# A change to a kernel

A Trainium2 kernel in raw Bass. Each change is traced through the code before it is run; then its result is given, and at the end why.

## The inputs

From the reference program:

~~~python
kernel_name = 'mk_seq_postln_d1_jaxref_r8_c8509b'
_drawn_inputs = setup_inputs
def setup_inputs(seed: int=0):
    np.random.seed(seed)
    _w = jnp.asarray
    def _L0_attn_setup():
        import jax, jax.numpy as jnp
        import numpy as np
        B, T, D, H = (2, 256, 128, 16)
        HD = D // H
        key = jax.random.key(seed)
        ks = jax.random.split(key, 9)
        w = lambda k, shp: jax.random.normal(k, shp, jnp.float32) * 0.02
        return {'x': jax.random.normal(ks[0], (B, T, D), jnp.float32), 'Wq': w(ks[1], (D, D)), 'bq': jnp.zeros((D,), jnp.float32), 'Wk': w(ks[2], (D, D)), 'bk': jnp.zeros((D,), jnp.float32), 'Wv': w(ks[3], (D, D)), 'bv': jnp.zeros((D,), jnp.float32), 'Wo': w(ks[4], (D, D)), 'bo': jnp.zeros((D,), jnp.float32), 'Wqs': w(ks[5], (3, HD)), 'bqs': jnp.zeros((3,), jnp.float32), 'Wks': w(ks[6], (3, HD)), 'bks': jnp.zeros((3,), jnp.float32), 'Wvs': w(ks[7], (3, HD)), 'bvs': jnp.zeros((3,), jnp.float32), 'temp': jnp.float32(1.0)}
    _L0_attn_in = _L0_attn_setup()
    def _L0_ffn_setup():
        import jax, jax.numpy as jnp
        import numpy as np
        HIDDEN = 128
        INTER = 512
        key = jax.random.key(seed)
        k1, k2, k3, k4, k5 = jax.random.split(key, 5)
        hidden_states = jax.random.normal(k1, (4, 256, HIDDEN), dtype=jnp.float32)
        W1 = jax.random.normal(k2, (HIDDEN, INTER), dtype=jnp.float32) * (1.0 / np.sqrt(HIDDEN))
        b1 = jax.random.normal(k3, (INTER,), dtype=jnp.float32) * 0.02
        W2 = jax.random.normal(k4, (INTER, HIDDEN), dtype=jnp.float32) * (1.0 / np.sqrt(INTER))
        b2 = jax.random.normal(k5, (HIDDEN,), dtype=jnp.float32) * 0.02
        return {'hidden_states': hidden_states, 'W1': W1, 'b1': b1, 'W2': W2, 'b2': b2}
    _L0_ffn_in = _L0_ffn_setup()
    _d = {'L0_attn_x': _L0_attn_in['x'], 'L0_attn_Wq': _L0_attn_in['Wq'], 'L0_attn_bq': _L0_attn_in['bq'], 'L0_attn_Wk': _L0_attn_in['Wk'], 'L0_attn_bk': _L0_attn_in['bk'], 'L0_attn_Wv': _L0_attn_in['Wv'], 'L0_attn_bv': _L0_attn_in['bv'], 'L0_attn_Wo': _L0_attn_in['Wo'], 'L0_attn_bo': _L0_attn_in['bo'], 'L0_attn_Wqs': _L0_attn_in['Wqs'], 'L0_attn_bqs': _L0_attn_in['bqs'], 'L0_attn_Wks': _L0_attn_in['Wks'], 'L0_attn_bks': _L0_attn_in['bks'], 'L0_attn_Wvs': _L0_attn_in['Wvs'], 'L0_attn_bvs': _L0_attn_in['bvs'], 'L0_attn_temp': _L0_attn_in['temp'], 'L0_ffn_W1': _L0_ffn_in['W1'], 'L0_ffn_b1': _L0_ffn_in['b1'], 'L0_ffn_W2': _L0_ffn_in['W2'], 'L0_ffn_b2': _L0_ffn_in['b2']}
    _x0 = _d['L0_attn_x']
    _d['L0_attn_x'] = jax.random.normal(jax.random.fold_in(jax.random.key(seed), 1), (4, 1024, 128), dtype=_x0.dtype)
    del _x0
    return _d
def setup_inputs(seed=0):
    import zlib
    import numpy as np
    out = dict(_drawn_inputs(seed))
    spreads = {'L0_attn_bq': (0.0, 0.8),
     'L0_attn_bk': (0.0, 0.8),
     'L0_attn_bv': (0.0, 0.387),
     'L0_attn_bo': (0.0, 0.1),
     'L0_attn_bqs': (0.0, 0.8),
     'L0_attn_bks': (0.0, 0.8),
     'L0_attn_bvs': (0.0, 0.8)}
    factors = {'L0_attn_Wq': 8.0,
     'L0_attn_Wk': 8.0,
     'L0_attn_Wv': 8.0,
     'L0_attn_Wqs': 8.0,
     'L0_attn_Wks': 8.0,
     'L0_attn_Wvs': 8.0,
     'L0_ffn_b1': 5.084,
     'L0_ffn_b2': 3.42}
    for name, (base, spread) in spreads.items():
        noise = np.random.default_rng([zlib.crc32(name.encode()), seed]).standard_normal(out[name].shape)
        drawn = base * np.exp(spread * noise) if base else spread * noise
        out[name] = jnp.asarray(drawn.astype(out[name].dtype))
    for name, factor in factors.items():
        out[name] = (out[name] * factor).astype(out[name].dtype)
    return out
~~~

## The kernel

This version passes the check below. Parts that the changes do not touch are left out, as marked.

~~~python
from contextlib import ExitStack
import numpy as np
import concourse.bass as bass
from concourse import mybir
F32 = mybir.dt.float32
BF16 = mybir.dt.bfloat16
ACT = mybir.ActivationFunctionType
ALU = mybir.AluOpType
AX_X = mybir.AxisListType.X
BATCH, TOK, D, H = 4, 1024, 128, 16
HD = D // H
INTER = 512
P = 128
HALF = TOK // 2
TILES = TOK // P
HT = HALF // P
GROUPS = 4
GH = H // GROUPS
UNITS = 2 * GROUPS
FC = INTER // P
KM = 6 * HD
KB = KM + 3
KS = KB + 3
FIRST_WARMING, WHILE_SPLIT, WARMING, KEEPING_WARM, WHILE_NORM = 8, 5, 10, 4, 8
C3 = 3 * H
CR = 64 + C3
VW = 32
EPS = 1e-5
TWO_ONES = float(np.array([0x3F803F80], np.uint32).view(np.float32)[0])
SCORE_RING, ROW_RING = 3, 2
_W = {}
# ... lines 32 to 38 left out
W_COLS = _at
W_FIRST = _W["wvT"][0]
COL = {"bq": 0, "bk": 1, "bv": 2, "bksAC": 3, "bvsBD": 4, "temp": 5, "sign": 6, "b1": 7}
COUNTS = {
# ... lines 43 to 50 left out
    "v": {"score": 1},
    "split": {"split": 1, "pool_step": 3},
    "split_first": {"split": 1, "dve_step": 3},
    "store_kb": {"kb_stored": 32},
    "stage_v": {"staged": 1},
    "max_split": {"max_split": 1, "pool_step": 3},
    "max_rows": {"turned": 1, "copied": 1, "max_stored": 16},
# ... lines 58 to 87 left out
NAMES = ("score", "row", "pv", "saved", "x", "split", "stored0", "stored1", "stored2", "stored3", "kb_stored", "loaded0", "loaded1", "loaded2", "loaded3",
         "staged", "max_split", "turned", "copied", "max_stored", "shift0", "shift1", "resid", "resid_bo", "ln_stats", "ln1", "x1_b2", "out",
         "out_stored", "recip", "o_tok", "crossed", "wo_added", "y_added", "rstd", "dve_step", "pool_step")
LOAD_DMAS, LOAD_KB_DMAS, SHIFT_DMAS, STORE_DMAS = 4, 2, 2, 6
KB_AT = 32
KB_ROWS = KB_AT + H
LEAD = 24
OPENING_STEPS = 10
HEAD_PAIRS = ((0, 2), (1, 3))
HEADS_ALONE = ((0, 1), (2, 3))
LAST_HEAD = HEAD_PAIRS[-1][-1]
PARTS = 2 * TILES
KQ = TOK // 4
PIECES, PT = 2, HT // 2
PIECE = PT * P
MOST = GROUPS - 1
PROBS_RING = 4
MAX_ROWS_AT = 11
MAX_AT = 16
def counts_of(job):
    kind, i = job[0], job[1]
    if kind == "store":
        return {f"stored{i}": 16 * STORE_DMAS}
    if kind == "load":
        return {f"loaded{i % GROUPS}": 16 * LOAD_DMAS}
    if kind == "load_kb":
        return {f"loaded{i % GROUPS}": 16 * LOAD_KB_DMAS}
    if kind == "max_rows":
        return COUNTS[kind] | {f"shift{i % 2}": 16 * SHIFT_DMAS}
    return COUNTS[kind]
def tail_jobs(half):
    jobs = {(0, 0): [("resid", half)], (0, 9): [("divide", half)], (1, 0): [("oT", half)], (1, 4): [("wo_staged", half)],
            (1, 6): [("wo_stats", half)], (1, 7): [("stats1", half)], (2, 0): [("x1T", half)],
            (3, 7): [("stats2", half)], (3, 13): [("store_out", half)]}
    for pair, at in enumerate((4, 6)):
        jobs[0, at] = [("norm_staged", (half, 2 * pair)), ("norm_staged", (half, 2 * pair + 1))]
    for n, at in enumerate((2, 4, 6, 8)):
        jobs[2, at] = [("ffn1", (half, n))]
    for t, at in enumerate((0, 2, 4, 6)):
        jobs[3, at] = [("ffn2_staged", (half, t))]
    return jobs
def closing_jobs():
    jobs = [("resid", 1), ("last_values", 0), ("last_saved", 0), ("norm_last", 0), ("last_saved", 1),
            ("norm_last", 1), ("oT_piece", 0), ("oT_piece", 1), ("wo_piece", 0), ("rstd", (0, 0)), ("wo_piece", 1),
            ("rstd", (0, 1)), ("x1_piece", 0), ("x1_piece", 1), ("warm", WHILE_NORM), ("x1T_piece", 0), ("warm", 2)]
    first = [(p, c) for p in range(PIECES) for c in range(FC)]
# ... lines 134 to 144 left out
PROJECT = {(0, 0): [("x_load", 0)],
           (1, 2): [("q", 0)], (1, 6): [("q", 1)], (1, 8): [("ac", 0)], (1, 9): [("split", 0)], (1, 12): [("ac", 1)],
           (2, 12): [("bd_staged", 0)], (2, 14): [("bd_staged", 1)], (3, 8): [("k", 0)], (3, 12): [("k", 1)], (3, 14): [("k", 2)],
           (4, 0): [("k", 3)], (4, 1): [("split", 1)], (4, 2): [("kbias", 0)], (4, 9): [("split", 2)],
           (4, 14): [("v", 0), ("store", 0), ("store_kb", 0)], (4, 15): [("store", 1)], (5, 2): [("v", 1)],
           (5, 4): [("store", 2)], (5, 6): [("store", 3)]}
PROJECT_FIRST = [("q", 0), ("q", 1), ("split_first", (0, 0)), ("ac", 0), ("ac", 1), ("bd", 0),
                 ("bd", 1), ("split_first", (0, 1)), ("k", 0), ("k", 1), ("k", 2), ("k", 3), ("kbias", 0), ("split_first", (1, 0)),
                 ("split_first", (1, 1)), ("split_first", (2, 0)), ("store", 0), ("store_kb", 0), ("load", 0),
                 ("load_kb", 0), ("store", 1), ("load", 1), ("load_kb", 1), ("store", 2), ("load", 2), ("load_kb", 2),
                 ("store", 3), ("load", 3), ("load_kb", 3), ("v", 0), ("v", 1), ("stage_v", 0), ("stage_v", 1), ("stage_v", 2),
                 ("stage_v", 3)]
class Step:
    def __init__(self, exp=None, heads=(), maxima=(), pv=None, finished=None, jobs=()):
        self.exp, self.heads, self.maxima, self.pv = exp, heads, list(maxima), pv
        self.finished, self.jobs = finished, list(jobs)
def max_tiles(first, last):
    return [(n // (2 * TILES), n % (2 * TILES) // GH, n % GH ^ 1) for n in range(first, last)]
def tiles_before(n, catching_up=False):
    due = n + LEAD
    return min(due, 2 * OPENING_STEPS + n + n // 2) if catching_up else due
def batch_steps(project_next, tail_before):
    steps = []
    for u in range(UNITS):
        for s in range(PARTS):
# ... lines 170 to 191 left out
                maxima = [tile for tile in maxima if tile[0] < UNITS]
            c, part = divmod(s, 2)
            any_before = tail_before or (u, c) != (0, 0)
            pv = divmod(u * TILES + c - 1, TILES) if part and any_before else None
            with_maxima = maxima or any(step.maxima and step.exp == (u, c) for step in steps)
            steps.append(Step((u, c), (HEAD_PAIRS if with_maxima else HEADS_ALONE)[part], maxima, pv, u - 1 if pv and c == 0 else None, jobs))
    return steps
def opening_steps():
    steps = [Step(jobs=[("weights", 0), ("x_load", 0)] + PROJECT_FIRST)]
    for step in range(OPENING_STEPS):
        chain = [("max_split", 0), ("warm", WHILE_SPLIT), ("max_rows", 0)] if step == TILES else []
        steps.append(Step(maxima=max_tiles(2 * step, 2 * step + 2), jobs=chain))
    steps[-1].jobs.append(("warm_on", WARMING))
    return steps
def closing_steps():
    return [Step(jobs=[job]) for job in closing_jobs()]
class Segment:
    def __init__(self, steps):
        self.steps = steps
        self.total = dict.fromkeys(NAMES, 0)
        self.number = {}
        for n, step in enumerate(steps):
            for hh in step.heads:
                self._count("score", ("exp", step.exp, hh))
            for tile in step.maxima:
                self._count("row", ("max", tile))
            if step.pv:
                self._count("pv", step.pv)
            if step.finished is not None:
                self._count("saved", step.finished)
            for job in step.jobs:
                for name, by in counts_of(job).items():
                    self._count(name, job, by)
    def _count(self, name, key, by=1):
        self.total[name] += by
        self.number[name, key] = self.total[name]
    def after(self, name, key):
        return self.base[name] + self.number.get((name, key), 0)
    def product(self, n):
        if ("pv", divmod(n, TILES)) in self.number:
            return self.after("pv", divmod(n, TILES))
        return self.base["pv"] - (-2 - n) if ("pv", (-1, TILES - 1)) in self.number else 0
def build(nc, x, x_t, w, out):
    opening = Segment(opening_steps())
    first = Segment(batch_steps(True, False))
# ... lines 237 to 240 left out
    def start_of(segment, i=0):
        before = {opening: [], first: [opening], middle: [opening, first], last: [opening, first] + [middle] * loops,
                  closing: [opening, first] + [middle] * loops + [last]}[segment]
        base = {n: sum(s.total[n] for s in before) for n in NAMES}
        if segment is middle:
            base = {n: i * middle.total[n] + base[n] if middle.total[n] else base[n] for n in NAMES}
        segment.base = base
        segment.opening, segment.closing = segment is opening, segment is closing
        segment.batch = {opening: -1, first: 0, middle: i + 1, last: BATCH - 1, closing: BATCH}[segment]
    def program(eng, emit):
        for segment in (opening, first):
            start_of(segment)
            emit(segment)
        for i in range(loops):
            start_of(middle, i)
            emit(middle)
        for segment in (last, closing):
            start_of(segment)
            emit(segment)
    def wait(eng, sem, count):
        if not isinstance(count, int) or count > 0:
            eng.wait_ge(sem, count)
    def last_of_group(i):
        return (GROUPS + i if i >= 0 else -1, TILES - 1)
    def alone(eng):
        eng.nop(nofuse=True)
    with ExitStack() as ctx:
        def sb(name, shape, dt):
            return ctx.enter_context(nc.sbuf_tensor(name, shape, dt))
# ... lines 270 to 272 left out
        ident_b = sb("ident_b", [P, P], BF16)
        w_ac = sb("w_ac", [P, 2 * CR], F32)
        b_ac = sb("b_ac", [P, 2], F32)
        wqs_s = sb("wqs_s", [P, P], F32)
        bqs_s = sb("bqs_s", [P, H], F32)
# ... lines 278 to 282 left out
        val = [sb("q_val", [P, TOK], F32), sb("k_val", [P, TOK], F32), sb("kb_val", [KB_ROWS, HALF], F32)]
        parts = [sb("q_parts", [P, 3, TOK], BF16), sb("k_parts", [P, 3, TOK], BF16), sb("kb_parts", [KB_ROWS, 3, HALF], BF16)]
        rest = sb("rest", [P, TOK], F32)
        v_next = sb("v_next", [P, TILES, D], F32)
        v_cur = sb("v_cur", [P, TILES, H, VW], F32)
        q_op = sb("q_op", [P, H // 2, TOK], BF16)
        k_op = sb("k_op", [P, H // 2, TOK], BF16)
        probs = sb("probs", [P, PROBS_RING, GH, HALF], F32)
        neg_max = sb("neg_max", [P, 2, GH, HT], F32)
        max_parts = sb("max_parts", [P, GH, VW], BF16)
# ... lines 293 to 307 left out
        minus_half = sb("minus_half", [P, HT], F32)
# ... lines 309 to 313 left out
        row_bank = [ctx.enter_context(nc.psum_tensor(f"row_bank{i}", [P, TOK], F32)) for i in range(ROW_RING)]
        score_bank = [ctx.enter_context(nc.psum_tensor(f"score_bank{i}", [P, HALF], F32)) for i in range(SCORE_RING)]
        pv_bank = ctx.enter_context(nc.psum_tensor("pv_bank", [P, HALF], F32))
        stacked = [nc.dram_tensor(f"stacked_{n}", (P, 6, TOK), BF16, kind="Internal").ap() for n in "qk"]
        stacked_kb = nc.dram_tensor("stacked_kb", (H, 3, TOK), BF16, kind="Internal").ap()
        stacked_max = nc.dram_tensor("stacked_max", (2, GH * VW, P), BF16, kind="Internal").ap()
        S = {n: ctx.enter_context(nc.semaphore(n)) for n in
             ("w_first", "w_rest", "zeros_ready", "cleared", "v_zeroed", "prepared", "score_filled", "score_read", "row_filled", "row_read",
              "pv_done", "attn_saved", "x_loaded", "parts_split", "group0_stored", "group1_stored",
              "group2_stored", "group3_stored", "kb_stored", "group0_loaded", "group1_loaded",
              "group2_loaded", "group3_loaded", "values_staged", "max_split", "max_turned", "max_copied", "max_stored", "shift0_loaded",
              "shift1_loaded", "resid_loaded", "resid_biased", "ln_stats", "rstd_ready", "ln1_done", "x1_biased", "out_ready", "out_stored",
              "sums_inverted", "o_divided", "last_pv", "last_saved", "crossed", "wo_added", "y_added", "dve_step", "pool_step")}
        group_stored = [S[f"group{g}_stored"] for g in range(GROUPS)]
        group_loaded = [S[f"group{g}_loaded"] for g in range(GROUPS)]
        shift_loaded = [S["shift0_loaded"], S["shift1_loaded"]]
        def W(name, a=0, n=None, rows=slice(0, P)):
            at, width = _W[name]
            return wt[rows, at + a:at + (width if n is None else a + n)]
        def col(name, i=0, rows=slice(0, P)):
            return W("cols", COL[name] + i, 1, rows)
        def half_of(t, h):
            return t[:, h * HALF:(h + 1) * HALF]
        def by_tile(bank):
            return bank.rearrange("p (t d) -> p t d", d=D)
        def piece_of(t, p):
            return t[:, p * PIECE:(p + 1) * PIECE]
        def tiles_of(t, p):
            return t[:, p * PT:(p + 1) * PT]
        def apart(bank):
            return bank.rearrange("p (b c) -> p b c", c=HALF)[:, :, 0:D]
        def head_rows(hh):
            return 64 * (hh % 2), hh // 2
        block = ctx.enter_context(nc.Block())
        @block.tensor
        def _(pe):
            def emit(seg):
                def score_slot(key):
                    n = seg.number["score", key] - 1
                    wait(pe, S["score_read"], seg.base["score"] + max(n - SCORE_RING + 1, 0))
                    return score_bank[n % SCORE_RING]
                def row_slot(key):
                    n = seg.number["row", key] - 1
                    wait(pe, S["row_read"], seg.base["row"] + max(n - ROW_RING + 1, 0))
                    return row_bank[n % ROW_RING]
                def scores(u, c, hh):
                    r, pair = head_rows(hh)
                    qh, g = divmod(u, GROUPS)
                    bank = score_slot(("exp", (u, c), hh))
                    rows = slice(r, r + KS)
                    nc.tensor.matmul(bank[:], k_op[rows, 2 * g + pair, c * P:(c + 1) * P],
                                     q_op[rows, 2 * g + pair, qh * HALF:(qh + 1) * HALF],
                                     start=True, stop=True).then_inc(S["score_filled"], 1)
                def max_pass(tiles):
                    for tile in tiles:
# ... lines 369 to 371 left out
                        if t == 0 and hh == 1:
                            wait(pe, group_loaded[g], seg.after(f"loaded{g}", ("load_kb", g)) if unit >= UNITS
                                 or unit < 2 else seg.after(f"loaded{g}", ("load_kb", g - GROUPS)))
                        bank = row_slot(("max", tile))
                        q0 = qh * HALF + t * P
                        for kh in range(2):
                            mm = nc.tensor.matmul(half_of(bank, kh), q_op[r:r + KB, 2 * g + pair, q0:q0 + P],
                                                  half_of(k_op[r:r + KB, 2 * g + pair], kh), start=True, stop=True)
                            if kh:
                                mm.then_inc(S["row_filled"], 1)
                            yield
                def values(u, c):
                    g = u % GROUPS
                    wait(pe, S["score_read"], seg.after("score", ("exp", (u, c), LAST_HEAD)))
                    if c == 0:
                        wait(pe, S["attn_saved"], seg.after("saved", u - 1))
                        if u < GROUPS:
                            wait(pe, S["values_staged"], seg.after("staged", ("stage_v", u - GROUPS)))
                    if c == MAX_ROWS_AT // 2:
                        wait(pe, S["max_copied"], seg.after("copied", ("max_rows", u + 1)))
                    for hh in range(GH):
                        mm = nc.tensor.matmul(pv_bank[VW * hh:VW * (hh + 1), :], v_cur[:, c, GH * g + hh, :],
                                              probs[:, c % PROBS_RING, hh, :], start=(c == 0),
                                              stop=(c in (MAX_ROWS_AT // 2 - 1, TILES - 1)), skip_group_check=True)
                    mm.then_inc(S["pv_done"], 1)
                def job(kind, i):
                    if kind == "weights":
                        pe.wait_ge(S["w_first"], 16)
# ... lines 400 to 421 left out
                    elif kind == "k":
                        if seg.opening:
                            wait(pe, S["row_read"], seg.after("row", ("bd", i // 2)))
                        else:
                            wait(pe, S["crossed"], seg.after("crossed", ("bd_staged", i // 2)))
                        if seg.opening and i == 0:
                            pe.wait_ge(S["prepared"], 6)
                        bank = score_slot((kind, i))
                        cols = slice(KQ * i, KQ * (i + 1))
                        nc.tensor.matmul(bank[:, 0:KQ], W("wkT"), xT[:, cols], start=True, stop=False)
# ... lines 432 to 464 left out
                            mm = nc.tensor.transpose(bank[:, g, :], attn[:, 1, g, i * P:(i + 1) * P], W("ident"))
# ... lines 466 to 471 left out
                            mm = nc.tensor.transpose(bank[:, n, :], attn[:, 1, MOST, at:at + P], W("ident"))
# ... lines 473 to 478 left out
                            mm = nc.tensor.transpose(bank[:, g, :], attn[:, half, g, t * P:(t + 1) * P], W("ident"))
# ... lines 480 to 489 left out
                            mm = nc.tensor.transpose(bank[:, t * P:(t + 1) * P], o_tok[:, t, :], W("ident"))
# ... lines 491 to 495 left out
                            mm = nc.tensor.transpose(bank[:, n * P:(n + 1) * P], o_tok[:, i * PT + n, :], W("ident"))
# ... lines 497 to 508 left out
                            mm = nc.tensor.transpose(bank[:, n * P:(n + 1) * P], x1[:, i * PT + n, :], W("ident"))
# ... lines 510 to 539 left out
                            mm = nc.tensor.transpose(bank[:, t * P:(t + 1) * P], x1[:, t, :], W("ident"))
# ... lines 541 to 555 left out
                for step in seg.steps:
# ... lines 557 to 564 left out
                            next(rows, None)
                    for _ in rows:
                        pass
                    if step.pv:
                        values(*step.pv)
                    for kind, i in step.jobs:
                        job(kind, i)
            pe.wait_ge(S["zeros_ready"], 1)
# ... lines 573 to 578 left out
                def filled(key):
                    n = seg.number["score", key] - 1
                    wait(act, S["score_filled"], seg.base["score"] + n + 1)
                    return score_bank[n % SCORE_RING]
# ... lines 583 to 651 left out
                        nc.scalar.activation(wo_raw[:], by_tile(bank), ACT.Identity).then_inc(S["score_read"], 1)
# ... lines 653 to 685 left out
        def _(dve):
            done = [0]
            def emit(seg):
                done[0] = 0
                def then(ins):
                    done[0] += 1
                    ins.then_inc(S["dve_step"], 1)
                    dve.wait_ge(S["dve_step"], seg.base["dve_step"] + done[0])
                def filled(key):
                    n = seg.number["row", key] - 1
                    wait(dve, S["row_filled"], seg.base["row"] + n + 1)
                    return row_bank[n % ROW_RING]
                def statistics(tiles):
                    for t in tiles:
                        last = nc.vector.bn_stats(stats[:, t, :], pre_ln[:, t, :])
                    return last
                def mean_and_variance(left):
                    then(statistics(range(HT - left, HT)))
                    alone(dve)
                    for t in range(HT):
                        last = nc.vector.bn_aggr(mean_var[:, t, :], stats[:, t, :])
                    last.then_inc(S["ln_stats"], 1)
                def piece_statistics(p):
                    then(statistics(range(p * PT, (p + 1) * PT)))
                    for t in range(p * PT, (p + 1) * PT):
                        last = nc.vector.bn_aggr(mean_var[:, t, :], stats[:, t, :])
                    then(last)
                    nc.vector.tensor_scalar(tiles_of(rstd, p), tiles_of(mean_var, p)[:, :, 1], EPS, None,
                                            ALU.add).then_inc(S["ln_stats"], 1)
                def normalise_piece(to, p):
                    for t in range(p * PT, (p + 1) * PT):
                        last = nc.vector.tensor_scalar(to[:, t, :], pre_ln[:, t, :], mean_var[:, t, 0:1],
                                                       rstd[:, t:t + 1], ALU.subtract, ALU.mult)
                    return last
                def job(kind, i):
# ... lines 721 to 726 left out
                    elif kind == "split_first":
# ... lines 728 to 731 left out
                        source = (("q", half), ("k", 2 * half + 1), ("kbias", 0))[which]
                        dve.wait_ge(S["score_read"], seg.after("score", source))
                        wait(dve, S["parts_split"], seg.after("split", (kind, i)) - 1)
                        then(nc.vector.tensor_copy(part[:, 0, :], v))
                        then(nc.vector.tensor_tensor(r, v, part[:, 0, :], ALU.subtract))
                        then(nc.vector.tensor_copy(part[:, 1, :], r))
                        nc.vector.tensor_tensor(part[:, 2, :], r, part[:, 1, :],
                                                ALU.subtract).then_inc(S["parts_split"], 1)
                    elif kind == "divide":
                        dve.wait_ge(S["score_read"], seg.after("score", ("norm_staged", (i, HT - 1))))
                        nc.vector.reciprocal(recip[:], o_raw[:, :, :, HD]).then_inc(S["sums_inverted"], 1)
                    elif kind == "wo_stats":
                        dve.wait_ge(S["wo_added"], seg.after("wo_added", ("wo_staged", i)))
                        statistics(range(HT // 2))
                    elif kind == "ffn2_staged":
                        half, t = i
                        if t:
                            dve.wait_ge(S["y_added"], seg.after("y_added", (kind, (half, t - 1))))
                            statistics([t - 1])
                    elif kind in ("norm_most", "norm_last"):
# ... lines 752 to 789 left out
                    elif kind == "stats2":
                        dve.wait_ge(S["y_added"], seg.after("y_added", ("ffn2_staged", (i, HT - 1))))
                        mean_and_variance(1)
                for step in seg.steps:
# ... lines 794 to 799 left out
                    for kind, i in step.jobs:
                        job(kind, i)
            nc.vector.memset(zeros[:].bitcast(F32), 0.0).then_inc(S["zeros_ready"], 1)
            nc.vector.memset(val[2][:], 0.0).then_inc(S["prepared"], 1)
            dve.wait_ge(S["w_first"], 16)
            nc.vector.tensor_scalar(bq_t[:], col("bq"), col("temp"), None, ALU.mult).then_inc(S["prepared"], 1)
            nc.vector.tensor_copy(ident_b[:], W("ident")).then_inc(S["prepared"], 1)
            nc.vector.memset(k_op[:].rearrange("p a t -> p (a t)").bitcast(F32), TWO_ONES).then_inc(S["cleared"], 1)
            dve.wait_ge(S["w_rest"], 16)
            nc.vector.tensor_scalar(wqs_s[0:CR], W("wqs", rows=slice(0, CR)), col("sign", rows=slice(0, CR)), None,
                                    ALU.mult).then_inc(S["prepared"], 1)
            nc.vector.tensor_scalar(bqs_s[0:CR], W("bqs", rows=slice(0, CR)), col("sign", rows=slice(0, CR)),
                                    col("temp", rows=slice(0, CR)), ALU.mult, ALU.mult).then_inc(S["prepared"], 1)
            nc.vector.memset(minus_half[:], -0.5).then_inc(S["prepared"], 1)
            nc.vector.memset(max_parts[:].rearrange("p h w -> p (h w)").bitcast(F32), 0.0).then_inc(S["prepared"], 1)
            program(dve, emit)
        @block.gpsimd
        def _(pool):
            def emit(seg):
                done = [0]
                def then(ins):
                    done[0] += 1
                    ins.then_inc(S["pool_step"], 1)
                    pool.wait_ge(S["pool_step"], seg.base["pool_step"] + done[0])
                    alone(pool)
                def normalise(to, key):
                    pool.wait_ge(S["ln_stats"], seg.after("ln_stats", key))
                    alone(pool)
                    then(nc.gpsimd.tensor_scalar(rstd[:], mean_var[:, :, 1], EPS, None, ALU.add))
                    then(nc.gpsimd.tensor_tensor(rstd[:], rstd[:], minus_half[:], ALU.pow))
                    for t in range(HT):
                        last = nc.gpsimd.tensor_scalar(to[:, t, :], pre_ln[:, t, :], mean_var[:, t, 0:1],
                                                       rstd[:, t:t + 1], ALU.subtract, ALU.mult)
                    return last
                def job(kind, i):
                    if kind == "split":
                        rows = KB_ROWS if i == 2 else P
                        v, part, r = val[i], parts[i], rest[0:rows, 0:HALF if i == 2 else TOK]
                        pool.wait_ge(S["score_read"], seg.after("score", (("q", 1), ("k", 3), ("kbias", 0))[i]))
                        alone(pool)
                        for g in range(GROUPS):
                            wait(pool, group_stored[g], seg.base[f"stored{g}"])
                            alone(pool)
                        wait(pool, S["kb_stored"], seg.base["kb_stored"])
# ... lines 844 to 846 left out
                        then(nc.gpsimd.tensor_copy(part[0:rows, 1, :], r))
                        nc.gpsimd.tensor_tensor(part[0:rows, 2, :], r, part[0:rows, 1, :],
                                                ALU.subtract).then_inc(S["parts_split"], 1)
                    elif kind == "max_split":
                        buf = i % 2
                        tile = ("max", (i, HT - 1, GH - 2))
                        pool.wait_ge(S["row_read"], seg.after("row", tile))
# ... lines 854 to 858 left out
                        then(nc.gpsimd.tensor_copy(part[1], r[:, 0]))
                        nc.gpsimd.tensor_tensor(part[2], r[:, 0], part[1], ALU.subtract).then_inc(S["max_split"], 1)
                    elif kind == "stage_v":
                        pool.wait_ge(S["score_read"], seg.after("score", ("v", 1 if i >= 0 else -1)))
                        if not seg.opening:
                            pool.wait_ge(S["pv_done"], seg.after("pv", last_of_group(i)))
# ... lines 865 to 936 left out
        def _(sp):
            def batch_rows(t, b, half=None):
                rows = t[bass.ds(b, 1)].rearrange("b (t p) d -> p (b t) d", p=P)
                return rows if half is None else rows[:, half * HT:(half + 1) * HT, :]
            def emit(seg):
                def job(kind, i):
# ... lines 943 to 951 left out
                    elif kind == "store":
                        wait(sp, group_loaded[i], seg.after(f"loaded{i}", ("load_kb", i - GROUPS)))
                        alone(sp)
                        rows = slice(GH * HD * i, GH * HD * (i + 1))
                        for op in range(2):
                            split = ("split_first", (op, 1)) if seg.opening else ("split", op)
                            sp.wait_ge(S["parts_split"], seg.after("split", split))
                            alone(sp)
                            for n, slots in ((0, slice(0, 3)), (1, slice(3, 5)), (2, slice(5, 6))):
# ... lines 961 to 963 left out
                                else:
                                    part = parts[1][rows, 0:width, :]
                                sp.dma_start(stacked[op][rows, slots, :], part).then_inc(group_stored[i], 16)
                    elif kind == "store_kb":
                        sp.wait_ge(S["parts_split"], seg.after("split", ("split_first", (2, 0)) if seg.opening
                                                               else ("split", 2)))
                        alone(sp)
# ... lines 971 to 976 left out
                    elif kind == "load":
                        g = i % GROUPS
                        sp.wait_ge(group_stored[g], seg.after(f"stored{g}", ("store", i)))
                        alone(sp)
                        if not seg.opening:
                            sp.wait_ge(S["pv_done"], seg.after("pv", last_of_group(i)))
                        for j in range(2):
                            heads = slice(GH * g + j, GH * (g + 1), 2)
                            pairs = slice(2 * g, 2 * g + 2)
                            for op, src in ((q_op, stacked[0]), (k_op, stacked[1])):
                                by_head = src.rearrange("(h d) s t -> h (d s) t", d=HD)
                                sp.dma_start(op[64 * j:64 * j + KM, pairs, :],
                                             by_head[heads].rearrange("h r t -> r h t"))\
                                    .then_inc(group_loaded[g], 16)
                    elif kind == "load_kb":
                        sp.wait_ge(S["kb_stored"], seg.after("kb_stored", ("store_kb", min(i, 0))))
                        alone(sp)
                        g = i % GROUPS
                        for j in range(2):
                            heads = slice(GH * g + j, GH * (g + 1), 2)
                            sp.dma_start(k_op[64 * j + KM:64 * j + KB, 2 * g:2 * g + 2, :],
                                         stacked_kb[heads].rearrange("h r t -> r h t")).then_inc(group_loaded[g], 16)
                    elif kind == "max_rows":
                        sp.wait_ge(S["max_copied"], seg.after("copied", (kind, i)))
                        sp.dma_start(stacked_max[i % 2], max_row[:]).then_inc(S["max_stored"], 16)
                        sp.wait_ge(S["max_stored"], seg.after("max_stored", (kind, i)))
                        qh, g = divmod(i % UNITS, GROUPS)
                        by_row = stacked_max[i % 2].rearrange("(a j w) q -> a j w q", a=2, j=2)[:, :, MAX_AT:MAX_AT + 3 * HT]\
# ... lines 1005 to 1035 left out
    bks, bvs, bqs = (np.asarray(i["L0_attn_" + n], f) for n in ("bks", "bvs", "bqs"))
    get = lambda n: np.asarray(i["L0_attn_" + n], f)
    w = np.zeros((P, W_COLS), f)
    def put(name, a, at=0):
        a = np.atleast_2d(a)
        w[0:a.shape[0], _W[name][0] + at:_W[name][0] + at + a.shape[1]] = a
# ... lines 1042 to 1064 left out
def kernel(**inputs):
    import concourse.bacc as bacc
    from concourse.bass_utils import run_bass_kernel_spmd
    nc = bacc.Bacc("TRN2", target_bir_lowering=False, num_devices=1)
    x_in = np.ascontiguousarray(inputs["L0_attn_x"])
    arrays = {"x": x_in, "x_t": np.ascontiguousarray(x_in.transpose(0, 2, 1)), "weights": pack(inputs)}
    x, x_t, w = (nc.dram_tensor(n, a.shape, F32, kind="ExternalInput").ap() for n, a in arrays.items())
    out = nc.dram_tensor("out", (BATCH, TOK, D), F32, kind="ExternalOutput").ap()
    build(nc, x, x_t, w, out)
    return run_bass_kernel_spmd(nc, [arrays], core_ids=[0]).results[0]["out"]
~~~

## The check

Each version is built for the chip and then run in the instruction-level simulator with its race detector on. The run must end, and the outputs must be finite and agree with the reference within bounds. A version can fail by a data race, a semaphore race, a deadlock, NaN or inf, wrong values, a read of memory that it has not written, or a refusal by the build. The simulator fills memory that was never written with NaN and refuses most reads of bytes that still belong to an earlier tile. The race detector takes semaphore waits and drains, with what follows from them, as order. Queue order serves between TensorE's matmuls and transposes, except in the row-tile case below; on another engine it does not order a compute instruction's write after an earlier compute instruction's read, whatever the distance. It also counts as data races, when nothing orders them, two engines on one PSUM bank and 32-partition quadrant, reads included; two matmuls from different row tiles of one tiling mode into one bank and quadrant; and two Pool instructions in which different Q7 cores both read or both write the same 16 partitions, the cores being counted from each operand's start partition. A wait on an engine's compute instruction covers its earlier compute instructions. Most reads of SBUF or PSUM bytes last written under another tensor's name are refused, padding included.

## Change 1, to the kernel above

~~~diff
--- before.py
+++ after.py
@@ -21,7 +21,7 @@
 KM = 6 * HD
 KB = KM + 3
 KS = KB + 3
-FIRST_WARMING, WHILE_SPLIT, WARMING, KEEPING_WARM, WHILE_NORM = 8, 5, 10, 4, 8
+FIRST_WARMING, WHILE_SPLIT, WARMING, KEEPING_WARM, WHILE_NORM = 8, 3, 10, 4, 8
 C3 = 3 * H
 CR = 64 + C3
 VW = 32
@@ -51,6 +51,12 @@
     "v": {"score": 1},
     "split": {"split": 1, "pool_step": 3},
     "split_first": {"split": 1, "dve_step": 3},
+    "split_late": {"split": 1, "pool_step": 3},
+    "prepare": {},
+    "prepare_late": {},
+    "store_part": {"stored0": 16 * 3},
+    "load_part": {"loaded0": 16 * 2},
+    "load_late": {},
     "store_kb": {"kb_stored": 32},
     "stage_v": {"staged": 1},
     "max_split": {"max_split": 1, "pool_step": 3},
@@ -93,6 +99,7 @@
 KB_ROWS = KB_AT + H
 LEAD = 24
 OPENING_STEPS = 10
+BEFORE_SPLIT = {5: 3, 6: 4, 7: 5}
 HEAD_PAIRS = ((0, 2), (1, 3))
 HEADS_ALONE = ((0, 1), (2, 3))
 LAST_HEAD = HEAD_PAIRS[-1][-1]
@@ -104,6 +111,7 @@
 PROBS_RING = 4
 MAX_ROWS_AT = 11
 MAX_AT = 16
+HALVED = {0: (4, 5, 6, 7), 1: (5, 7), 2: (5,), 3: (5,), 4: (4, 5, 6), 5: (3, 4, 6, 7), 6: (5, 6, 7), 7: (4, 5, 6, 7)}
 def counts_of(job):
     kind, i = job[0], job[1]
     if kind == "store":
@@ -148,16 +156,18 @@
            (4, 0): [("k", 3)], (4, 1): [("split", 1)], (4, 2): [("kbias", 0)], (4, 9): [("split", 2)],
            (4, 14): [("v", 0), ("store", 0), ("store_kb", 0)], (4, 15): [("store", 1)], (5, 2): [("v", 1)],
            (5, 4): [("store", 2)], (5, 6): [("store", 3)]}
-PROJECT_FIRST = [("q", 0), ("q", 1), ("split_first", (0, 0)), ("ac", 0), ("ac", 1), ("bd", 0),
-                 ("bd", 1), ("split_first", (0, 1)), ("k", 0), ("k", 1), ("k", 2), ("k", 3), ("kbias", 0), ("split_first", (1, 0)),
-                 ("split_first", (1, 1)), ("split_first", (2, 0)), ("store", 0), ("store_kb", 0), ("load", 0),
-                 ("load_kb", 0), ("store", 1), ("load", 1), ("load_kb", 1), ("store", 2), ("load", 2), ("load_kb", 2),
-                 ("store", 3), ("load", 3), ("load_kb", 3), ("v", 0), ("v", 1), ("stage_v", 0), ("stage_v", 1), ("stage_v", 2),
-                 ("stage_v", 3)]
+PROJECT_FIRST = [("q", 0), ("ac", 0), ("split_first", (0, 0)), ("prepare", 0), ("bd", 0), ("ac", 1), ("bd", 1), ("k", 0),
+                 ("k", 1), ("k", 2), ("k", 3), ("kbias", 0), ("split_first", (1, 0)), ("split_first", (1, 1)),
+                 ("split_first", (2, 0)), ("prepare_late", 0), ("q", 1), ("split_late", 0), ("store_part", (0, 0)),
+                 ("load_part", (0, 0)), ("store_part", (1, 0)), ("store_part", (1, 1)), ("store_kb", 0), ("load_part", (1, None)),
+                 ("load_kb", 0), ("store_part", (0, 1)), ("store", 1), ("load_late", 0), ("load", 1), ("load_kb", 1),
+                 ("store", 2), ("load", 2), ("load_kb", 2), ("store", 3), ("load", 3), ("load_kb", 3), ("v", 0), ("v", 1),
+                 ("stage_v", 0), ("stage_v", 1), ("stage_v", 2), ("stage_v", 3)]
 class Step:
-    def __init__(self, exp=None, heads=(), maxima=(), pv=None, finished=None, jobs=()):
+    def __init__(self, exp=None, heads=(), maxima=(), pv=None, finished=None, jobs=(), pv_first=None, tokens=(0, HALF)):
         self.exp, self.heads, self.maxima, self.pv = exp, heads, list(maxima), pv
         self.finished, self.jobs = finished, list(jobs)
+        self.pv_first, self.tokens = pv_first, tokens
 def max_tiles(first, last):
     return [(n // (2 * TILES), n % (2 * TILES) // GH, n % GH ^ 1) for n in range(first, last)]
 def tiles_before(n, catching_up=False):
@@ -192,14 +202,20 @@
                 maxima = [tile for tile in maxima if tile[0] < UNITS]
             c, part = divmod(s, 2)
             any_before = tail_before or (u, c) != (0, 0)
-            pv = divmod(u * TILES + c - 1, TILES) if part and any_before else None
+            product = divmod(u * TILES + c - 1, TILES) if any_before else None
+            halved = product and c in HALVED[u]
+            pv = product if part else None
+            pv_first = product if halved and not part else None
             with_maxima = maxima or any(step.maxima and step.exp == (u, c) for step in steps)
-            steps.append(Step((u, c), (HEAD_PAIRS if with_maxima else HEADS_ALONE)[part], maxima, pv, u - 1 if pv and c == 0 else None, jobs))
+            steps.append(Step((u, c), (HEAD_PAIRS if with_maxima else HEADS_ALONE)[part], maxima, pv, u - 1 if pv and c == 0 else None, jobs,
+                              pv_first, (HALF // 2, HALF) if halved else (0, HALF)))
     return steps
 def opening_steps():
     steps = [Step(jobs=[("weights", 0), ("x_load", 0)] + PROJECT_FIRST)]
     for step in range(OPENING_STEPS):
         chain = [("max_split", 0), ("warm", WHILE_SPLIT), ("max_rows", 0)] if step == TILES else []
+        if step in BEFORE_SPLIT:
+            chain = [("warm", BEFORE_SPLIT[step])]
         steps.append(Step(maxima=max_tiles(2 * step, 2 * step + 2), jobs=chain))
     steps[-1].jobs.append(("warm_on", WARMING))
     return steps
@@ -321,7 +337,7 @@
              ("w_first", "w_rest", "zeros_ready", "cleared", "v_zeroed", "prepared", "score_filled", "score_read", "row_filled", "row_read",
               "pv_done", "attn_saved", "x_loaded", "parts_split", "group0_stored", "group1_stored",
               "group2_stored", "group3_stored", "kb_stored", "group0_loaded", "group1_loaded",
-              "group2_loaded", "group3_loaded", "values_staged", "max_split", "max_turned", "max_copied", "max_stored", "shift0_loaded",
+              "group2_loaded", "group3_loaded", "late_loaded", "values_staged", "max_split", "max_turned", "max_copied", "max_stored", "shift0_loaded",
               "shift1_loaded", "resid_loaded", "resid_biased", "ln_stats", "rstd_ready", "ln1_done", "x1_biased", "out_ready", "out_stored",
               "sums_inverted", "o_divided", "last_pv", "last_saved", "crossed", "wo_added", "y_added", "dve_step", "pool_step")}
         group_stored = [S[f"group{g}_stored"] for g in range(GROUPS)]
@@ -372,6 +388,8 @@
                         if t == 0 and hh == 1:
                             wait(pe, group_loaded[g], seg.after(f"loaded{g}", ("load_kb", g)) if unit >= UNITS
                                  or unit < 2 else seg.after(f"loaded{g}", ("load_kb", g - GROUPS)))
+                            if unit == GROUPS and seg is first:
+                                pe.wait_ge(S["late_loaded"], 32)
                         bank = row_slot(("max", tile))
                         q0 = qh * HALF + t * P
                         for kh in range(2):
@@ -380,8 +398,7 @@
                             if kh:
                                 mm.then_inc(S["row_filled"], 1)
                             yield
-                def values(u, c):
-                    g = u % GROUPS
+                def values_ready(u, c):
                     wait(pe, S["score_read"], seg.after("score", ("exp", (u, c), LAST_HEAD)))
                     if c == 0:
                         wait(pe, S["attn_saved"], seg.after("saved", u - 1))
@@ -389,11 +406,13 @@
                             wait(pe, S["values_staged"], seg.after("staged", ("stage_v", u - GROUPS)))
                     if c == MAX_ROWS_AT // 2:
                         wait(pe, S["max_copied"], seg.after("copied", ("max_rows", u + 1)))
+                def values(u, c, tokens):
+                    g = u % GROUPS
                     for hh in range(GH):
-                        mm = nc.tensor.matmul(pv_bank[VW * hh:VW * (hh + 1), :], v_cur[:, c, GH * g + hh, :],
-                                              probs[:, c % PROBS_RING, hh, :], start=(c == 0),
+                        mm = nc.tensor.matmul(pv_bank[VW * hh:VW * (hh + 1), tokens], v_cur[:, c, GH * g + hh, :],
+                                              probs[:, c % PROBS_RING, hh, tokens], start=(c == 0),
                                               stop=(c in (MAX_ROWS_AT // 2 - 1, TILES - 1)), skip_group_check=True)
-                    mm.then_inc(S["pv_done"], 1)
+                    return mm
                 def job(kind, i):
                     if kind == "weights":
                         pe.wait_ge(S["w_first"], 16)
@@ -425,7 +444,7 @@
                         else:
                             wait(pe, S["crossed"], seg.after("crossed", ("bd_staged", i // 2)))
                         if seg.opening and i == 0:
-                            pe.wait_ge(S["prepared"], 6)
+                            pe.wait_ge(S["prepared"], 4)
                         bank = score_slot((kind, i))
                         cols = slice(KQ * i, KQ * (i + 1))
                         nc.tensor.matmul(bank[:, 0:KQ], W("wkT"), xT[:, cols], start=True, stop=False)
@@ -565,8 +584,13 @@
                             next(rows, None)
                     for _ in rows:
                         pass
+                    if step.pv_first:
+                        values_ready(*step.pv_first)
+                        values(*step.pv_first, slice(0, step.tokens[0]))
                     if step.pv:
-                        values(*step.pv)
+                        if step.tokens[0] == 0:
+                            values_ready(*step.pv)
+                        values(*step.pv, slice(*step.tokens)).then_inc(S["pv_done"], 1)
                     for kind, i in step.jobs:
                         job(kind, i)
             pe.wait_ge(S["zeros_ready"], 1)
@@ -737,6 +761,18 @@
                         then(nc.vector.tensor_copy(part[:, 1, :], r))
                         nc.vector.tensor_tensor(part[:, 2, :], r, part[:, 1, :],
                                                 ALU.subtract).then_inc(S["parts_split"], 1)
+                    elif kind == "prepare":
+                        dve.wait_ge(S["w_rest"], 16)
+                        signs = col("sign", rows=slice(0, CR))
+                        nc.vector.tensor_scalar(wqs_s[0:CR], W("wqs", rows=slice(0, CR)), signs, None,
+                                                ALU.mult).then_inc(S["prepared"], 1)
+                        nc.vector.tensor_scalar(bqs_s[0:CR], W("bqs", rows=slice(0, CR)), signs,
+                                                col("temp", rows=slice(0, CR)), ALU.mult, ALU.mult).then_inc(S["prepared"], 1)
+                    elif kind == "prepare_late":
+                        nc.vector.memset(minus_half[:], -0.5).then_inc(S["prepared"], 1)
+                        nc.vector.memset(max_parts[:].rearrange("p h w -> p (h w)").bitcast(F32), 0.0)\
+                            .then_inc(S["prepared"], 1)
+                        nc.vector.tensor_copy(ident_b[:], W("ident")).then_inc(S["prepared"], 1)
                     elif kind == "divide":
                         dve.wait_ge(S["score_read"], seg.after("score", ("norm_staged", (i, HT - 1))))
                         nc.vector.reciprocal(recip[:], o_raw[:, :, :, HD]).then_inc(S["sums_inverted"], 1)
@@ -801,17 +837,9 @@
                         job(kind, i)
             nc.vector.memset(zeros[:].bitcast(F32), 0.0).then_inc(S["zeros_ready"], 1)
             nc.vector.memset(val[2][:], 0.0).then_inc(S["prepared"], 1)
+            nc.vector.memset(k_op[:].rearrange("p a t -> p (a t)").bitcast(F32), TWO_ONES).then_inc(S["cleared"], 1)
             dve.wait_ge(S["w_first"], 16)
             nc.vector.tensor_scalar(bq_t[:], col("bq"), col("temp"), None, ALU.mult).then_inc(S["prepared"], 1)
-            nc.vector.tensor_copy(ident_b[:], W("ident")).then_inc(S["prepared"], 1)
-            nc.vector.memset(k_op[:].rearrange("p a t -> p (a t)").bitcast(F32), TWO_ONES).then_inc(S["cleared"], 1)
-            dve.wait_ge(S["w_rest"], 16)
-            nc.vector.tensor_scalar(wqs_s[0:CR], W("wqs", rows=slice(0, CR)), col("sign", rows=slice(0, CR)), None,
-                                    ALU.mult).then_inc(S["prepared"], 1)
-            nc.vector.tensor_scalar(bqs_s[0:CR], W("bqs", rows=slice(0, CR)), col("sign", rows=slice(0, CR)),
-                                    col("temp", rows=slice(0, CR)), ALU.mult, ALU.mult).then_inc(S["prepared"], 1)
-            nc.vector.memset(minus_half[:], -0.5).then_inc(S["prepared"], 1)
-            nc.vector.memset(max_parts[:].rearrange("p h w -> p (h w)").bitcast(F32), 0.0).then_inc(S["prepared"], 1)
             program(dve, emit)
         @block.gpsimd
         def _(pool):
@@ -847,6 +875,17 @@
                         then(nc.gpsimd.tensor_copy(part[0:rows, 1, :], r))
                         nc.gpsimd.tensor_tensor(part[0:rows, 2, :], r, part[0:rows, 1, :],
                                                 ALU.subtract).then_inc(S["parts_split"], 1)
+                    elif kind == "split_late":
+                        v, r = half_of(val[0], 1), half_of(rest, 1)
+                        part = [parts[0][:, n, HALF:TOK] for n in range(3)]
+                        pool.wait_ge(S["score_read"], seg.after("score", ("q", 1)))
+                        alone(pool)
+                        pool.wait_ge(S["parts_split"], seg.after("split", ("split_first", (2, 0))))
+                        alone(pool)
+                        then(nc.gpsimd.tensor_copy(part[0], v))
+                        then(nc.gpsimd.tensor_tensor(r, v, part[0], ALU.subtract))
+                        then(nc.gpsimd.tensor_copy(part[1], r))
+                        nc.gpsimd.tensor_tensor(part[2], r, part[1], ALU.subtract).then_inc(S["parts_split"], 1)
                     elif kind == "max_split":
                         buf = i % 2
                         tile = ("max", (i, HT - 1, GH - 2))
@@ -952,9 +991,12 @@
                     elif kind == "store":
                         wait(sp, group_loaded[i], seg.after(f"loaded{i}", ("load_kb", i - GROUPS)))
                         alone(sp)
+                        if i == 0 and seg is first:
+                            sp.wait_ge(S["late_loaded"], 32)
+                            alone(sp)
                         rows = slice(GH * HD * i, GH * HD * (i + 1))
                         for op in range(2):
-                            split = ("split_first", (op, 1)) if seg.opening else ("split", op)
+                            split = (("split_late", 0), ("split_first", (1, 1)))[op] if seg.opening else ("split", op)
                             sp.wait_ge(S["parts_split"], seg.after("split", split))
                             alone(sp)
                             for n, slots in ((0, slice(0, 3)), (1, slice(3, 5)), (2, slice(5, 6))):
@@ -988,6 +1030,31 @@
                                 sp.dma_start(op[64 * j:64 * j + KM, pairs, :],
                                              by_head[heads].rearrange("h r t -> r h t"))\
                                     .then_inc(group_loaded[g], 16)
+                    elif kind == "store_part":
+                        op, half = i
+                        split = ("split_late", 0) if i == (0, 1) else ("split_first", i)
+                        sp.wait_ge(S["parts_split"], seg.after("split", split))
+                        alone(sp)
+                        for n, slots in ((0, slice(0, 3)), (1, slice(3, 5)), (2, slice(5, 6))):
+                            width = slots.stop - slots.start
+                            if op == 0:
+                                part = half_of(parts[0][0:GH * HD, n, :], half).unsqueeze(1)\
+                                    .broadcast_to([GH * HD, width, HALF])
+                            else:
+                                part = parts[1][0:GH * HD, 0:width, half * HALF:(half + 1) * HALF]
+                            sp.dma_start(stacked[op][0:GH * HD, slots, half * HALF:(half + 1) * HALF], part)\
+                                .then_inc(group_stored[0], 16)
+                    elif kind in ("load_part", "load_late"):
+                        op, half = i if kind == "load_part" else (0, 1)
+                        to = group_loaded[0] if kind == "load_part" else S["late_loaded"]
+                        tokens = slice(0, TOK) if op else slice(half * HALF, (half + 1) * HALF)
+                        sp.wait_ge(group_stored[0], seg.after("stored0", ("store_part", (op, 1 if op else half))))
+                        alone(sp)
+                        by_head = stacked[op].rearrange("(h d) s t -> h (d s) t", d=HD)
+                        for j in range(2):
+                            sp.dma_start((q_op, k_op)[op][64 * j:64 * j + KM, 0:2, tokens],
+                                         by_head[j:GH:2, :, tokens].rearrange("h r t -> r h t"))\
+                                .then_inc(to, 16)
                     elif kind == "load_kb":
                         sp.wait_ge(S["kb_stored"], seg.after("kb_stored", ("store_kb", min(i, 0))))
                         alone(sp)
~~~

### Trace

1. Hunks in order.
   - `WHILE_SPLIT` 5→3.
   - New `COUNTS` rows.
   - `BEFORE_SPLIT` adds warm jobs at opening steps 5, 6, 7.
   - `HALVED` is a table of (u, c).
   - `PROJECT_FIRST` is reordered: group 0 goes by parts and q's second half goes last.
   - `Step` and `batch_steps` gain `pv_first` and `tokens`.
   - New semaphore `late_loaded`.
   - PE: a `late_loaded` wait in `max_pass`, `values` split in two, `prepared` 6→4.
   - DVE: the setup moves into `prepare` and `prepare_late`.
   - Pool: `split_late`.
   - SP: `store_part`, `load_part`, `load_late`, and a guard in `store`.

2. Do the halved products keep PSUM accumulation right? `start=(c == 0)`, and by the Trainium skill's PSUM page a `first_mm` matmul clears the bits of the whole bank × quadrant. Two started halves would lose the first half at the next product. The product issued at step c is c-1, so a started half needs c = 1 in `HALVED`. The smallest entry is 3 (u=5), giving product 2. Every halved matmul therefore has start False and adds to bits set by the full-width product 0. For u=0: c=4 part 0 does product 3 on columns 0:256, part 1 does 256:512. Together they cover each column once.

3. Are the waits of the halved products kept? Part 0 calls `values_ready(*step.pv_first)`. Part 1 has `tokens[0]` = 256 and skips it, but PE already waited in the step before. Product 3 needs the exps of (u,3) up to `LAST_HEAD` = 3; head 3 is in part 1 of both head orders, one step earlier, so ACT owes it before anything of part 0. An unhalved step has tokens (0, 512), calls `values_ready` and runs full width, as before.
   - `pv_done` rises once, on the second half. Completion in PE order covers the first, so reuse of `probs[:, c % 4]` by a wait on `pv_done` stays covered.
   - `_count("pv", step.pv)` is still once per product.

4. Product 5 waits for `max_copied`, and stop is set at c = 4. With c=6 halved (u = 0, 4, 5, 6, 7) this wait comes at part 0 of c=6, which is s=12. `MAX_ROWS_AT` = 11 suggests that the job is at s=11, in the step before; its placement line is left out. PE would then issue the turning before this wait, and the copy would need nothing from s=12. No cycle shows. Product 4, halved at c=5, finishes at part 1, and `values(...)` precedes `step.jobs`, so the turning still follows both halves.
   - Does anything else call `values` with two arguments? `last_values` is in left-out lines; it has its own semaphore `last_pv`, and its body cannot be read.

5. Counts of group 0. `stored0`: (0,0) 48, (1,0) 96, (1,1) 144, (0,1) 192. SP issue order gives:
   - `load_part (0,0)` waits for 48 with only three DMAs issued.
   - `load_part (1, None)` asks for key (1,1) = 144 with nine issued.
   - `load_late` takes (0,1) = 192 with all twelve issued.

   Each wait is for everything issued so far, so no later DMA's partial increments can fill it, the hazard the Trainium skill's DMA page names. `loaded0`: 32, 64, then `load_kb` 96, equal to the old 64+32. PE's first tile of group 0 waits for 96.

6. Shapes. `rows` for group 0 is 0:32. `half_of(parts[0][0:32, n, :], half)` is [32,512], broadcast to [32,width,512], and the destination is [32,width,512]. For k, `parts[1][0:32, 0:width, half]` keeps the slot scheme. `by_head[j:4:2, :, tokens]` is [2,48,512 or 1024], turned to r h t against `[64j:64j+48, 0:2, tokens]`. With half None, op is 1 and the slice of None is never evaluated.

7. Who writes q_op columns 512:1024 of group 0 before they are read? Opening maxima are 20 tiles: unit 0 and the first four of unit 1, so qh=0, columns below 512. Unit 4 is the first with g=0, qh=1. Its first tile is (t=0, hh=0^1=1), where `unit == GROUPS and seg is first` waits for 32. Lead 24 puts unit 4 in `first`, and its exps come later on PE. Groups 1 to 3 get whole loads, after `store` has waited for `split_late`. `load_late` writes columns disjoint from what PE reads meanwhile.

8. Is the late read of `stacked[0]` safe from the next store? In `first`, `store` 0 waits for `late_loaded` 32 before writing. The next load of q_op by SP follows that. Middle segments need no guard, since the value stays at 32.

9. `parts_split`: (0,0)=1, (1,0)=2, (1,1)=3, (2,0)=4, `split_late`=5. The old total was 5 as well. Pool waits for 4 before it increments, so DVE and Pool increments cannot swap, and Pool's use of `rest` follows all DVE use. It also waits for `score_read` of ("q",1), covering `val[0]`. Three `then` calls match `pool_step` 3, and DVE's four splits give 12. The operands are in SBUF, legal for Pool.

10. `prepared`. Order is now val[2]=1, bq_t=2, wqs_s=3, bqs_s=4, minus_half=5, max_parts=6, ident_b=7. PE's wait for 4 covers wqs_s and bqs_s. The old 6 also covered ident_b; does its use still have an order? `max_split` waits for `row_read`, which DVE raises for maxima after `prepare_late` in its program; a wait on an engine's compute instruction covers its earlier compute instructions. Pool's `max_split` increment then leads to the turning, and PE itself waits for `row_read` in `row_slot`. The same chain covers max_parts and minus_half. ACT's and other `prepared` waits are left out.
    - `prepare` waits only for `w_rest`, after a split that needs q0. PE's q0 and ac0 come before the wait in k, so no cycle appears.

11. Clearing of k_op. DVE's memset precedes `split_first`, and the k load follows stores that waited for `parts_split`. The initialiser of q_op, and any SP wait on `cleared`, is left out; the earlier q load leans on it.

12. Slots follow the job list on every engine: q0, ac, k, kbias, q1 through the score ring. `k` still waits for bd through `row_read`. ("warm", 3) now occurs twice in the opening, at steps 5 and 8, and would share a number if warm counted a ring slot; the warm row and job are left out.

13. The riskiest new access is the late half of q_op. It is closed by `pe.wait_ge(S["late_loaded"], 32)` for the reader and by the SP wait in `store` for the stacked rows. The PSUM halving is closed by `HALVED` having no entry 1. What remains is in unseen lines, among them `cleared`, other `prepared` waits, warm's count, `last_values`. The printed lines point to a pass.

Verdict before the run: it passes the check (chance of passing: 82 in 100).

### Result

The version passed the check.

## Why change 1 passed

A near version failed with a semaphore race:

~~~text
SemaphoreRace: SP (I-13592) increments semaphore 119:group0_loaded from 96 to 112 and is not ordered after PE (I-112)'s wait for it >= 96, which can be met by SP (I-13572) (incremented it to 80), SP (I-13573) (incremented it to 96) and also by SP (I-13573) (incremented it to 96) and this update: on hardware the wait may pass after either.
~~~

From that version to this one (the hunks that bear on the fault; 2 others are left out):

~~~diff
--- before.py
+++ after.py
@@ -160,5 +161,5 @@
                  ("split_first", (2, 0)), ("prepare_late", 0), ("q", 1), ("split_late", 0), ("store_part", (0, 0)),
                  ("load_part", (0, 0)), ("store_part", (1, 0)), ("store_part", (1, 1)), ("store_kb", 0), ("load_part", (1, None)),
-                 ("load_kb", 0), ("store_part", (0, 1)), ("store", 1), ("load_part", (0, 1)), ("load", 1), ("load_kb", 1),
+                 ("load_kb", 0), ("store_part", (0, 1)), ("store", 1), ("load_late", 0), ("load", 1), ("load_kb", 1),
                  ("store", 2), ("load", 2), ("load_kb", 2), ("store", 3), ("load", 3), ("load_kb", 3), ("v", 0), ("v", 1),
                  ("stage_v", 0), ("stage_v", 1), ("stage_v", 2), ("stage_v", 3)]
@@ -388,4 +389,6 @@
                             wait(pe, group_loaded[g], seg.after(f"loaded{g}", ("load_kb", g)) if unit >= UNITS
                                  or unit < 2 else seg.after(f"loaded{g}", ("load_kb", g - GROUPS)))
+                            if unit == GROUPS and seg is first:
+                                pe.wait_ge(S["late_loaded"], 32)
                         bank = row_slot(("max", tile))
                         q0 = qh * HALF + t * P
@@ -989,4 +992,7 @@
                         wait(sp, group_loaded[i], seg.after(f"loaded{i}", ("load_kb", i - GROUPS)))
                         alone(sp)
+                        if i == 0 and seg is first:
+                            sp.wait_ge(S["late_loaded"], 32)
+                            alone(sp)
                         rows = slice(GH * HD * i, GH * HD * (i + 1))
                         for op in range(2):
@@ -1039,6 +1045,7 @@
                             sp.dma_start(stacked[op][0:GH * HD, slots, half * HALF:(half + 1) * HALF], part)\
                                 .then_inc(group_stored[0], 16)
-                    elif kind == "load_part":
-                        op, half = i
+                    elif kind in ("load_part", "load_late"):
+                        op, half = i if kind == "load_part" else (0, 1)
+                        to = group_loaded[0] if kind == "load_part" else S["late_loaded"]
                         tokens = slice(0, TOK) if op else slice(half * HALF, (half + 1) * HALF)
                         sp.wait_ge(group_stored[0], seg.after("stored0", ("store_part", (op, 1 if op else half))))
@@ -1048,5 +1055,5 @@
                             sp.dma_start((q_op, k_op)[op][64 * j:64 * j + KM, 0:2, tokens],
                                          by_head[j:GH:2, :, tokens].rearrange("h r t -> r h t"))\
-                                .then_inc(group_loaded[0], 16)
+                                .then_inc(to, 16)
                     elif kind == "load_kb":
                         sp.wait_ge(S["kb_stored"], seg.after("kb_stored", ("store_kb", min(i, 0))))
~~~

The place most easily broken is the late load of group 0's second q half. It is issued after `("load_kb", 0)`, while PE's first group-0 tile waits for `group0_loaded` at the `load_kb` count: 32 + 32 + 32 = 96.

In the near version the job was `("load_part", (0, 1))` and its two DMAs incremented `group_loaded[0]`. The message shows it: PE's wait for 96 can be met by SP I-13572 (to 80) and I-13573 (to 96), while I-13592 raises the same semaphore from 96 to 112 with no order after that wait. The rule behind the message: an increment that a `>=` wait on DMA increments did not count must be ordered after that wait or after the increments that the wait counted. The Trainium skill's DMA page gives the chip reason: two DMAs in flight on one semaphore can fill a count before the earlier data has landed.

The passing version sends these increments elsewhere: `to = group_loaded[0] if kind == "load_part" else S["late_loaded"]`. Nothing then increments `group0_loaded` past 96 until the load of the next batch. The data keep their order through `pe.wait_ge(S["late_loaded"], 32)` at unit 4 (2 × 16 = 32), and the `stacked[0]` rows through the same wait in `store` 0 of `first`.

The trace in hindsight. The forecast was right. Steps 5 and 7 decided it: `loaded0` ends at 96, and the late half has its own semaphore, awaited before unit 4. Step 5 cited the shared-semaphore hazard for `stored0`; for `loaded0` it gave only the total and did not ask whether a later increment could meet PE's wait, which is the near version's fault. Steps 4, 10, 11 and 12 rested partly on left-out lines (`last_values`, other `prepared` waits, `cleared`, warm's count); the pass settles these doubts for the simulator only.

To carry over. When a DMA load is split and part of it is issued later, check whether the late part's increments land on a semaphore for which a consumer may still be waiting at the earlier count; if so, and if that wait keeps its count, the late part needs its own semaphore, or an order after that wait or after the increments that the wait counts.
